# A change to a kernel

A Trainium2 kernel in Tile. Each change is traced through the code before it is run; then its result is given, and at the end why.

## The inputs

The reference program's inputs, by name, type and shape:

~~~text
x: float32 [4, 512, 512]
ctx_1024: float32 [4, 512, 256]
L0_xattn_Wq: float32 [128, 256]
L0_xattn_bq: float32 [128]
L0_xattn_Wk: float32 [128, 256]
L0_xattn_bk: float32 [128]
L0_ffn_ln1_w: float32 [512]
L0_ffn_ln2_w: float32 [512]
L0_ffn_wq: float32 [512, 2048]
L0_ffn_wk: float32 [512, 2048]
L0_ffn_wv: float32 [512, 2048]
L0_ffn_wo: float32 [2048, 512]
L0_ffn_gate_w: float32 [16, 512]
L0_ffn_eg_w: float32 [16, 352, 512]
L0_ffn_eu_w: float32 [16, 352, 512]
L0_ffn_ed_w: float32 [16, 512, 352]
L0_ffn_sg_w: float32 [704, 512]
L0_ffn_su_w: float32 [704, 512]
L0_ffn_sd_w: float32 [512, 704]
~~~

## The kernel

This version passes the check below. Parts that the changes do not touch are left out, as marked.

~~~python
import math
from contextlib import ExitStack
import concourse.bass as bass
import concourse.tile as tile
from concourse import mybir
from concourse.masks import make_identity
from concourse._compat import with_exitstack
F16 = mybir.dt.float16
F32 = mybir.dt.float32
I32 = mybir.dt.int32
U32 = mybir.dt.uint32
AF = mybir.ActivationFunctionType
ALU = mybir.AluOpType
AX = mybir.AxisListType
P = 128
B, S, D = 4, 512, 512
T = B * S
C = D // P
NT = S // P
CC = 256 // P
H, HD = 16, 128
G = 8
HG = H // G
GW = HG * HD
E, K, I = 16, 6, 352
SI = 704
G2 = 2 * I
IP = 3 * P
SR = SI - 5 * P
LB = T // P
CAP = 832
STEPS, DC = (3, 10), 32
CAPS = [CAP - DC * sum(r >= s for s in STEPS) for r in range(E)]
OFFS = [1 + sum(CAPS[:r]) for r in range(E + 1)]
FB = min(CAPS) // P
CUT = FB // 2 * P
CW = CAP - CUT
HB = 64
ON = 60
ROWS = E * T + 1
WS = 256.0
HS = 16.0
VS = 64.0
PS = 4096.0
GS = 8.0
LAG = 1
MLAG = 2
PSC = 1.0 / (HS * WS)
@with_exitstack
def xattn_moe_block_kernel(ctx: ExitStack, tc: tile.TileContext, x, xT, ctxT, wqkx, bqk, ln1, ln2,
                           wqk, wv, wo, gate, ew0, ew1, ed, sgu, sd, out, stop=None):
    nc = tc.nc
    const = ctx.enter_context(tc.tile_pool(name="const", bufs=1))
    hpool = ctx.enter_context(tc.tile_pool(name="hpool", bufs=4))
    dram = ctx.enter_context(tc.tile_pool(name="dram", bufs=1, space=bass.MemoryType.DRAM))
    psum = ctx.enter_context(tc.tile_pool(name="psum", bufs=1, space=bass.MemoryType.PSUM))
    NB = dict(a=3, s=3, w=2)
    def bank(tag, name):
        return psum.tile([P, 512], F32, tag=tag, name=name, bufs=NB[tag])
    pin = tc.keep_in_program_order
    def split(hi, lo, src, scale):
        return (nc.scalar.activation(hi, src, AF.Copy, scale=scale),
                nc.vector.scalar_tensor_tensor(lo, src, scale, hi, ALU.mult, ALU.subtract))
    def split1(hi, lo, src, eng=nc.vector):
        return (nc.scalar.activation(hi, src, AF.Copy),
                eng.tensor_tensor(lo, src, hi, ALU.subtract))
    def mm3(o, terms, start=True, stop=True, hold=None):
        n = len(terms)
        for j, (lh, ll, rh, rl) in enumerate(terms):
            ins = nc.tensor.matmul(o, lh, rh, start=start and j == 0, stop=False)
            if hold and j == 0:
                after(ins, hold)
            nc.tensor.matmul(o, lh, rl, start=False, stop=False)
            ins = nc.tensor.matmul(o, ll, rh, start=False, stop=stop and j == n - 1)
        return ins
    def flip(o, i):
        return nc.sync.dma_start_transpose(out=o, in_=i)
    def after(ins, first):
        tc.add_manual_dep(ins.ins, first.ins.name,
                          mybir.DependencyInfo(mybir.DependencyClass.NoSync, mybir.DependencyReason.DATA),
                          reason="order on the queue")
    mhalf = const.tile([P, NT], F32, name="mhalf")
    nc.vector.memset(mhalf, -0.5)
    def rsqrt(o, v, eps):
        n = o.shape[1]
        nc.vector.tensor_scalar(o, v, eps, None, ALU.add)
        return nc.gpsimd.tensor_tensor(o, o, mhalf[:, :n], ALU.pow)
    ident = const.tile([P, P], F32, name="ident")
    make_identity(nc, ident)
    tri = const.tile([P, P], F32, name="tri")
# ... lines 91 to 93 left out
    causal = const.tile([P, S], F32, name="causal")
    nc.vector.memset(causal, 0.0)
    nc.vector.tensor_scalar(causal[:, S - P:], tri, -1e9, None, ALU.mult)
    su = const.tile([P, P], F16, name="su")
    nc.vector.tensor_copy(su, tri)
    onesm = const.tile([P, P], F16, name="onesm")
    nc.vector.memset(onesm, 1.0)
    ioi = const.tile([P, E], I32, name="ioi")
    nc.gpsimd.iota(ioi, pattern=[[1, E]], base=0, channel_multiplier=0)
    ioe = const.tile([P, E], F32, name="ioe")
    nc.vector.tensor_copy(ioe, ioi)
    kp1 = const.tile([P, K], F32, name="kp1")
    nc.vector.tensor_scalar(kp1, ioe[:, :K], 1.0, None, ALU.add)
    ebase = const.tile([P, E], F32, name="ebase")
    nc.vector.tensor_scalar(ebase, ioe, float(T), 1.0, ALU.mult, ALU.add)
    iopi = const.tile([P, 1], I32, name="iopi")
    nc.gpsimd.iota(iopi, pattern=[[0, 1]], base=0, channel_multiplier=1)
    iop = const.tile([P, 1], F32, name="iop")
    nc.vector.tensor_copy(iop, iopi)
    hid_d = [dram.tile([P, NT, D], F32, name=f"hid_d{b}") for b in range(B)]
    x1_d = [dram.tile([P, NT, D], F32, name=f"x1_d{b}") for b in range(B)]
    wqk_d = [dram.tile([P, 2048], F16, name=f"wqk_d{h}") for h in range(H)]
    wv_d = [dram.tile([P, 8 * GW], F16, name=f"wv_d{g}") for g in range(G)]
    wo_d = [dram.tile([P, 2 * HG * D], F16, name=f"wo_d{g}") for g in range(G)]
    xs_d = dram.tile([ROWS, 2 * D], F16, name="xs_d")
    r_d = [dram.tile([P, NT, D], F32, name=f"r_d{b}") for b in range(B)]
    y_d = dram.tile([OFFS[E], D], F32, name="y_d")
    yo_d = dram.tile([ROWS, D], F32, name="yo_d")
    cw = const.tile([P, B * NT, K], F32, name="cw")
    tid = const.tile([P, B * NT, K], F32, name="tid")
    slot = const.tile([P, B * NT, K], F32, name="slot")
    slotu = const.tile([P, B * NT, K], U32, name="slotu")
    macc = const.tile([P, E], F16, tag="macc", name="macc0", bufs=3)
    nc.vector.memset(macc, 0.0)
    scat = []
    zz = {}
# ... lines 130 to 132 left out
    rp = rctx.enter_context(tc.tile_pool(name="rp", bufs=1, reuse_waits="tile"))
    h2ps = {}
    bctx = ctx.enter_context(ExitStack())
    def bpool(name, bufs=2, stack=None):
        return (stack or bctx).enter_context(tc.tile_pool(name=name, bufs=bufs, reuse_waits="tile"))
    actx = ctx.enter_context(ExitStack())
    ap_ = actx.enter_context(tc.tile_pool(name="ap", bufs=1, side="right", reuse_waits="tile"))
    at_ = actx.enter_context(tc.tile_pool(name="at", bufs=2, side="right", reuse_waits="tile"))
    asm = actx.enter_context(tc.tile_pool(name="asm", bufs=4, side="right", reuse_waits="tile"))
# ... lines 142 to 149 left out
    def feed(b):
        return nc.gpsimd if b > 1 else nc.sync
    def ctx_load(b):
        t = stg.tile([P, 1024], F32, tag="st", name="ct32").rearrange("p (c s) -> p c s", c=CC)
        feed(b).dma_start(t, ctxT[b])
        return t
    zero = causal[:, :S // 2].bitcast(F16)
    def warm(n, first=None):
        ps = bank("w", "warm")
        for _ in range(n):
            ins = nc.tensor.matmul(ps, onesm, zero, start=True, stop=True)
            if first:
                after(ins, first)
    warm(10)
    ct0 = ctx_load(0)
    wx32 = at_.tile([P, 2 * CC * P], F32, tag="f", name="wx32")
    nc.sync.dma_start(wx32, wqkx.rearrange("p a c d -> p (a c d)"))
    wxp = ap_.tile([P, 2, 2 * CC * P], F16, name="wxp")
    split(wxp[:, 0], wxp[:, 1], wx32, WS)
    bx = ap_.tile([P, 2], F32, name="bx")
    nc.sync.dma_start(bx, bqk)
    ln1b = ap_.tile([P, D], F32, name="ln1b")
    early_st, x2s = {}, {}
    def xattn(b):
        ct32 = ctx_load(b) if b else ct0
        def turned(j):
            t = (stg if b else wg).tile([P, 1024], F32, tag="st" if b else "wo", name="xT32")
            feed(b).dma_start(t, xT[b, j])
            return t
        if b == 0:
            xT32 = [turned(j) for j in range(2)]
        xt = (ap_ if b else x2p).tile([P, NT, D], F32, tag="xt" if b else "x2", name=f"xt{b}")
        feed(b).dma_start(xt, x[b].rearrange("(t p) d -> p t d", p=P))
        if b == 0:
            nc.sync.dma_start(ln1b, ln1.partition_broadcast(P))
            for nm, src in (("wqk0", wqk[0]), ("wv0", wv[0])):
                t = vp.tile([P, NT, 2, GW], F16, tag="vt", name=f"{nm}_st")
                early_st[nm] = t.rearrange("p t a d -> p (t a d)").bitcast(F32)
                nc.sync.dma_start(early_st[nm], src)
        ctp = ap_.tile([P, 2, CC, S], F16, tag="lnp", name="ctp")
        for j, ins in enumerate(split(ctp[:, 0], ctp[:, 1], ct32, HS)):
            if b == 1:
                after(ins, zz["calm"][j])
        spare = dict(pm=[(he, "pe3"), (xp, "h2"), (he, "pe3"), (xp, "x1t")],
                     pn=[(hq, "qk0"), (hq, "qk1"), (he, "pn3"), (rp, "h2p")], hh=[(he, "pn3"), (rp, "h2p")])
        spare.update(hu=spare["pm"], qf=spare["pm"])
        used = {}
        def tmp(nm, dt):
            n = 1024 if dt is F16 else S
            if b:
                return at_.tile([P, n], dt, tag="h" if dt is F16 else "f", name=nm)
            i = used[nm] = used.get(nm, -1) + 1
            pool, tag = spare[nm][i % len(spare[nm])]
            return pool.tile([P, n], dt, tag=tag, name=nm, bufs={"h2": 1, "x1t": 1, "h2p": 4}.get(tag))
        def pair(t):
            return t, t[:, :S], t[:, S:]
        def wide(nm):
            return (ap_ if b else ht).tile([P, 2 * C, S], F16, tag=nm if b else "pt", name=f"{nm}{b}")
        lnp = None if b else wide("lnp")
        ptp = wide("ptp")
        rs = asm.tile([P, NT], F32, name="rs4", bufs=2)
        nb = asm.tile([P, NT], F32, name="nb4", bufs=2)
        def stats():
            mv = asm.tile([P, NT, 2], F32, name="mvs", bufs=2)
            for m in range(NT):
                st = asm.tile([P, 6], F32, name="st")
                ins = nc.vector.bn_stats(st, xt[:, m, :])
                if b < 2:
                    after(ins, zz["hh", 0] if b else zz["sm", 0][1])
                nc.vector.bn_aggr(mv[:, m, :], st)
            ins = nc.vector.tensor_scalar(rs, mv[:, :, 1], 1e-5, PS * PS, ALU.add, ALU.mult)
# ... lines 221 to 226 left out
        def center(t):
            nc.gpsimd.tensor_scalar(xt[:, t, :], xt[:, t, :], nb[:, t:t + 1], None, ALU.add)
        def turn(j, t):
            hi, lo = (lnp[:, o + 2 * j:o + 2 * j + 2, :].rearrange("p c s -> p (c s)") for o in (0, C))
            ins = nc.scalar.activation(hi, t, AF.Copy)
            if b == 0:
                after(ins, zz["qf"])
            nc.gpsimd.tensor_tensor(lo, t, hi, ALU.subtract)
        qk = []
        for a in range(2):
            ps = bank("a", f"xq{b}_{a}")
            w0 = [a * CC * P + c * P for c in range(CC)]
            zz["xq"] = mm3(ps, [(wxp[:, 0, w0[c]:w0[c] + P], wxp[:, 1, w0[c]:w0[c] + P],
                      ctp[:, 0, c, :], ctp[:, 1, c, :]) for c in range(CC)],
                hold=zz["xm", 0, 3] if b == 1 and a >= 1 else None)
            t = ap_.tile([P, 2, S], F16, name=f"xqk{a}")
            qf = tmp("qf", F32)
            nc.scalar.activation(t[:, 0], ps, AF.Identity, bias=bx[:, a:a + 1], scale=PSC)
            zz["qf"] = nc.scalar.activation(qf, ps, AF.Identity, bias=bx[:, a:a + 1], scale=PSC)
            nc.vector.tensor_tensor(t[:, 1], qf, t[:, 0], ALU.subtract)
            qk.append(t)
        if b == 0:
            warm(8, zz["xq"])
# ... lines 250 to 254 left out
        for m in range(NT):
# ... lines 256 to 265 left out
            ps = bank("s", f"en{b}_{m}")
            last = mm3(ps, [(qk[0][:, 0, ml], qk[0][:, 1, ml], qk[1][:, 0], qk[1][:, 1])])
            nm = asm.tile([P, 1], F32, name="nm")
            ins = nc.vector.tensor_reduce(nm, ps, AX.X, ALU.max, negate=True)
            if b == 1:
                after(ins, zz["hh", 0])
            pm = tmp("pm", F32)
            sm = asm.tile([P, 1], F32, name="sm")
            nc.scalar.activation(pm, ps, AF.Exp, bias=nm, accum_out=sm)
            rc = asm.tile([P, 1], F32, name="rc")
            nc.vector.reciprocal(rc, sm)
            nc.vector.tensor_scalar(rc, rc, PS, None, ALU.mult)
            pn, hi, lo = pair(tmp("pn", F16))
            zz["sm", b] = split(hi, lo, pm, rc)
            zz["ptp", b] = flip(ptp[:, :, ml], pn)
            yield
        if b == 0:
            stats()
            after(nc.vector.tensor_scalar(ln1b, ln1b, HS, None, ALU.mult), zz["calm"][1])
            for t in range(NT):
                center(t)
            warm(22, last)
        if b < 2:
            x2s[b] = x2p.tile([P, NT, D], F32, tag="x2", name="x2")
        hT[b] = hpool.tile([P, 2 * C, S], F16, tag="hT", name=f"hT{b}")
        for t in range(NT):
            ps = bank("w", f"xm{b}_{t}")
            tl = slice(t * P, (t + 1) * P)
            xv = xt[:, t, :]
            zz["xm", b, t] = mm3(ps, [(lnp[:, c, tl], lnp[:, C + c, tl], ptp[:, c], ptp[:, C + c]) for c in range(C)])
            nc.vector.scalar_tensor_tensor(xv, ps, rs[:, t:t + 1], xv, ALU.mult, ALU.add)
            q = nc.gpsimd if b else nc.sync
            q.dma_start(x1_d[b][:, t, :], xv)
            st = asm.tile([P, 6], F32, name="st")
            nc.vector.bn_stats(st, xv)
            mv = asm.tile([P, 2], F32, name="mv")
            nc.vector.bn_aggr(mv, st)
            r2 = asm.tile([P, 2], F32, name="r2")
            nc.vector.tensor_scalar(r2[:, 0:1], mv[:, 1:2], 1e-5, None, ALU.add)
            nc.vector.tensor_scalar(r2[:, 1:2], mv[:, 1:2], 1.0 + 1e-6, 1e-11, ALU.mult, ALU.add)
            nc.gpsimd.tensor_tensor(r2, r2, mhalf[:, :2], ALU.pow)
            hu = tmp("hu", F32)
            nc.vector.scalar_tensor_tensor(hu, xv, mv[:, 0:1], ln1b, ALU.subtract, ALU.mult)
            yield
            nb = asm.tile([P, 1], F32, name="nb")
            nc.vector.scalar_tensor_tensor(nb, mv[:, 0:1], -1.0, r2[:, 0:1], ALU.mult, ALU.mult)
            hd = x2s[b][:, t] if b < 2 else tmp("hd", F32)
            nc.gpsimd.tensor_scalar(hd, xv, r2[:, 0:1], nb, ALU.mult, ALU.add)
            if b >= 2:
                q.dma_start(hid_d[b][:, t, :], hd)
            if stop == "A":
                nc.sync.dma_start(out[b, tl], hd)
            yield
            hh, hi, lo = pair(tmp("hh", F16))
            zz["hh", b] = split(hi, lo, hu, r2[:, 1:2])[1]
            zz["hT", b] = flip(hT[b][:, :, tl], hh)
            yield
    if stop == "A":
        for b in range(B):
            for _ in xattn(b):
                pass
        return
    bg = [xattn(b) for b in range(B)]
    def step(b, n=1):
        for _ in range(n):
            next(bg[b], None)
    step(0, 99)
    ln2b = const.tile([P, D], F32, name="ln2b")
    nc.sync.dma_start(ln2b, ln2.partition_broadcast(P))
    after(nc.vector.tensor_scalar(ln2b, ln2b, HS, None, ALU.mult), zz["calm"][1])
    zrow = xp.tile([1, D], F32, tag="x1t", name="zrow", bufs=1)
    nc.vector.memset(zrow, 0.0)
    nc.gpsimd.dma_start(y_d[0:1, :], zrow)
    nc.gpsimd.dma_start(yo_d[0:1, :], zrow)
    g32 = const.tile([P, C * E], F32, name="g32")
    nc.sync.dma_start(g32, gate)
    gtp = const.tile([P, 2, C, E], F16, name="gtp")
    gtf = gtp.rearrange("p a c e -> p a (c e)")
    for j, ins in enumerate(split(gtf[:, 0], gtf[:, 1], g32, WS)):
        after(ins, zz["calm"][j])
    step(1, 1 + 2 * NT)
    shx = {}
    def shared_pool():
        actx.close()
        sp = ctx.enter_context(tc.tile_pool(name="sp", bufs=1, side="right", reuse_waits="tile"))
        shx["p"] = ctx.enter_context(tc.tile_pool(name="ac0", bufs=1, side="right", reuse_waits="tile"))
        shw = shx["w"] = sp.tile([P, 2, C * 2 * SI], F16, name="shw")
        sdw = shx["d"] = sp.tile([P, 2, 6 * D], F16, name="sdw")
        for j in range(0, C * 2 * SI, 1024):
            pieces.append((shw[:, :, j:min(j + 1024, C * 2 * SI)], sgu[:, j:min(j + 1024, C * 2 * SI)]))
        for j in range(0, 6 * D, 1024):
            pieces.append((sdw[:, :, j:j + 1024], sd[:, j:j + 1024]))
    held, partner, seen, soon = {}, {}, set(), {}
    def wqk_of(b, h, behind=None):
        return fetch(b, h // HG, wp, "wqk", 1024, wqk[h], wqk_d[h], f"wqk{h}", behind)
    def wv_of(b, g, behind=None):
        return fetch(b, g, wg, "wv", C * GW, wv[g], wv_d[g], f"wv{g}", behind)
    def wo_of(b, g, behind=None):
        return fetch(b, g, wg, "wo", HG * D, wo[g], wo_d[g], f"wo{g}", behind)
    def fetch(b, g, pool, tag, n, src, scr, nm, behind=None):
        if behind and (nm not in seen or nm in soon):
            return
        if held.get(nm, (None,))[0] == (b, g):
            return None if behind else held.pop(nm)[1]
        w = soon.pop(nm, None)
        if w is None:
            w = pool.tile([P, 2, n], F16, tag=tag, name=f"{nm}_{b}")
            if nm in seen:
                ins = nc.scalar.dma_start(w.rearrange("p a n -> p (a n)"), scr)
                if behind:
                    after(ins, behind)
        if behind:
            soon[nm] = w
            return
        if (b, g) in partner:
            held[nm] = partner[b, g], w
        if nm in seen:
            return w
        seen.add(nm)
        first = nm in early_st
        if first:
            st_ = early_st[nm]
        else:
            st_ = stg.tile([P, 1024], F32, tag="st", name=f"{nm}_st")
            q = nc.sync if nm == "wqk1" else nc.gpsimd
            ins = q.dma_start(st_[:, :n], src)
            if nm == "wqk1":
                after(ins, zz["hT", 0])
        for j, ins in enumerate(split(w[:, 0], w[:, 1], st_[:, :n], WS)):
            if first:
                after(ins, zz["nb"] if j else zz["calm"][0])
        ins = (nc.sync if nm == "wqk0" else nc.gpsimd).dma_start(scr, w.rearrange("p a n -> p (a n)"))
        if nm != "wqk0":
            zz["pad"] = ins
        if nm == "wqk0":
            after(ins, zz["ptp", 0])
        return w
    pieces = []
    loaded = []
    def shared_weights():
        if loaded:
            dst, st_ = loaded.pop()
            for ins in split(dst[:, 0], dst[:, 1], st_, WS):
                pin(ins)
            if not pieces:
                nc.vector.tensor_copy(dst[SR:, 0, D:], dst[:SR, 1, D:])
        if pieces:
            dst, src = pieces.pop(0)
            n = src.shape[1]
            st_ = stg.tile([P, 1024], F32, tag="st", name="shst")[:, :n]
            pin(nc.gpsimd.dma_start(st_, src))
            loaded.append((dst, st_))
    mark = const.tile([1, 1], F16, name="mark")
    def pace(src):
        ins = nc.gpsimd.tensor_copy(mark, src)
        if "rrs" in zz:
            after(ins, zz["rrs"])
        for s in scats:
            after(ins, s)
        scats[:] = [ins]
    def scatter(n):
        while scat and n:
            tt, k = scat.pop(0)
            ins = nc.gpsimd.indirect_dma_start(
                out=xs_d, out_offset=bass.IndirectOffsetOnAxis(ap=slotu[:, tt, k:k + 1], axis=0),
                in_=h2ps[tt], in_offset=None)
            tc.declare_no_dep(ins.ins, group="scat", reason="the slots differ")
            tc.add_to_no_dep_group("scat", ins.ins)
            if scats:
                after(ins, scats[0])
            scats.append(ins)
            n -= 1
    scats = []
    def pad_rows(e):
        r = e * T + CAP + 1 - 3 * HB
        dst = xs_d[r:r + 3 * HB, :].rearrange("r d -> (r d)").rearrange("(p a n) -> p a n", p=P, a=2)
        src = causal[:, :S - P].bitcast(F16).unsqueeze(1).to_broadcast([P, 2, 2 * (S - P)])
        after(nc.gpsimd.dma_start(dst, src), zz["pad"])
    def route1(b, x2):
        ms = bsm.tile([P, NT], F32, name="rms")
        for t in range(NT):
            sq = (he.tile([P, D], F16, tag="pe1", name="rsq") if b == B - 1 else
                  xp.tile([P, D], F16, tag="h2", name="rsq", bufs=1))
            nc.scalar.activation(sq, x2[:, t, :], AF.Square, scale=1.0 / math.sqrt(D),
                                 accum_out=ms[:, t:t + 1])
        rr = bsm.tile([P, NT], F32, name="rrs")
        zz["rrs"] = rsqrt(rr, ms, 1e-6)
        h2T[b] = hpool.tile([P, 2 * C, S], F16, tag="hT", name=f"h2T{b}")
        for t in range(NT):
            tt = b * NT + t
            tl = slice(t * P, (t + 1) * P)
            h2 = (he.tile([P, D], F32, tag="pe3", name="h2") if b == B - 1 else
                  xp.tile([P, D], F32, tag="h2", name="h2", bufs=1))
            nc.vector.scalar_tensor_tensor(h2, x2[:, t, :], rr[:, t:t + 1], ln2b, ALU.mult, ALU.mult)
            h2p = h2ps[tt] = rp.tile([P, 2 * D], F16, tag="h2p", name="h2p", bufs=4)
            split1(h2p[:, :D], h2p[:, D:], h2, nc.vector if b == B - 1 else nc.gpsimd)
            zz["flip"] = flip(h2T[b][:, :, tl], h2p)
            if b < B - 1:
                rest.append((b, t, x2))
        if b == B - 1:
            pace(h2p[0:1, D:D + 1])
            for t, x1t in enumerate(x1s):
                after(nc.gpsimd.tensor_tensor(x1t, x1t, x2[:, t, :], ALU.add), scats[0])
                nc.gpsimd.dma_start(r_d[b][:, t, :], x1t)
    x1s = []
    def last_residual(b):
        for t, (pool, tag) in enumerate([(he, "pn3"), (he, "pn3"), (xp, "x1t"), (xp, "h2")]):
            x1t = pool.tile([P, D], F32, tag=tag, name="x1t", **({} if pool is he else dict(bufs=1)))
            nc.gpsimd.dma_start(x1t, x1_d[b][:, t, :])
            x1s.append(x1t)
    rest = []
    def rest_step():
        if rest:
            b, t, x2 = rest.pop(0)
            x1t = xp.tile([P, D], F32, tag="x1t", name="x1t", bufs=1)
            ins = nc.gpsimd.dma_start(x1t, x1_d[b][:, t, :])
            for s in scats[-1:]:
                after(ins, s)
            nc.gpsimd.tensor_tensor(x1t, x1t, x2[:, t, :], ALU.add)
            nc.gpsimd.dma_start(r_d[b][:, t, :], x1t)
    def route2(b):
        lg = bank("s", f"lg{b}")
        for t in range(NT):
            tl = slice(t * P, (t + 1) * P)
            n = 0
            for c in range(C):
                for a in range(2):
                    for e in range(2):
                        ins = nc.tensor.matmul(lg[:, t * E:(t + 1) * E], h2T[b][:, a * C + c, tl], gtp[:, e, c, :],
                                               start=n == 0, stop=n == 15)
                        if b == B - 1 and n == 0:
                            after(ins, zz["gu"])
                        n += 1
        bs = slice(b * NT, (b + 1) * NT)
        lgv = lg[:, :NT * E].rearrange("p (t e) -> p t e", e=E)
        mx = rp.tile([P, NT], F32, name="gmx", bufs=1)
        nc.vector.tensor_reduce(mx, lgv, AX.X, ALU.max)
        pr = rp.tile([P, NT, E], F32, name="gpr", bufs=1)
        nc.vector.tensor_tensor(pr, lgv, mx.unsqueeze(2).to_broadcast([P, NT, E]), ALU.subtract)
        zz["exp"] = nc.scalar.activation(pr, pr, AF.Exp, scale=PSC)
        sm = rp.tile([P, NT], F32, name="gsm", bufs=1)
        nc.vector.tensor_reduce(sm, pr, AX.X, ALU.add)
        rc = rp.tile([P, NT], F32, name="grc", bufs=1)
        nc.vector.reciprocal(rc, sm)
        nc.vector.tensor_tensor(pr, pr, rc.unsqueeze(2).to_broadcast([P, NT, E]), ALU.mult)
        v8 = rp.tile([P, NT, 8], F32, name="v8", bufs=1)
        i8 = rp.tile([P, NT, 8], U32, name="i8", bufs=1)
# ... lines 513 to 515 left out
        sv = rp.tile([P, NT], F32, name="gsv", bufs=1)
        nc.vector.tensor_reduce(sv, v8[:, :, :K], AX.X, ALU.add)
        rv = rp.tile([P, NT], F32, name="grv", bufs=1)
        nc.vector.reciprocal(rv, sv)
        ix = rp.tile([P, NT, K], F32, name="ix", bufs=1)
        nc.vector.tensor_copy(ix, i8[:, :, :K])
        oh = rp.tile([P, NT * K, E], F32, name="oh", bufs=1)
# ... lines 523 to 525 left out
        mf = rp.tile([P, NT, E], F32, name="mf", bufs=1)
        nc.vector.tensor_reduce(mf, oh.rearrange("p (t k) e -> p t e k", k=K), AX.X, ALU.add)
        mm = rp.tile([P, NT, E], F16, name="mm", bufs=1)
        nc.vector.tensor_copy(mm, mf)
        cs = mf
        for sft in (1, 2, 4, 8):
            nx = rp.tile([P, NT, E], F32, name="rcs", bufs=2)
# ... lines 533 to 537 left out
        zz[b] = oh, mm, cs, pr
    def route3(b):
# ... lines 540 to 543 left out
        for t in range(NT):
            o = rk[:, t * E:(t + 1) * E]
            ins = nc.tensor.matmul(o, su, mm[:, t, :], start=True, stop=False)
            if b == B - 1:
                after(ins, zz["gu"])
            nc.tensor.matmul(o, onesm, macc, start=False, stop=True)
            m2 = const.tile([P, E], F16, tag="macc", name=f"macc{b}_{t}", bufs=3)
            nc.gpsimd.tensor_tensor(m2, macc, mm[:, t, :], ALU.add)
            macc = m2
        rb = rp.tile([P, NT, E], F32, name="rb", bufs=1)
# ... lines 554 to 556 left out
        w4 = rp.tile([P, NT * K, E], F32, name="w4", bufs=1)
# ... lines 558 to 568 left out
        for t in range(NT):
            for k in range(K):
                scat.append((b * NT + t, k))
    vts, aos, qks, pts = {}, {}, {}, {}
    def values(b, g):
        hb = hT[b]
        wvt = wv_of(b, g).rearrange("p a (c d) -> p a c d", c=C)
        vt = vts[b, g] = vp.tile([P, NT, 2, GW], F16, tag="vt", name="vt")
        for t2 in range(0, NT, 2):
# ... lines 578 to 580 left out
            for t in range(t2, t2 + 2):
                tl = slice(t * P, (t + 1) * P)
                mm3(ps[:, t - t2], [(hb[:, c, tl], hb[:, C + c, tl], wvt[:, 0, c], wvt[:, 1, c])
                                    for c in range(C)])
            split(vt[:, t2:t2 + 2, 0], vt[:, t2:t2 + 2, 1], ps, VS * PSC)
    def queries(b, h):
        hb = hT[b]
        wt = wqk_of(b, h).rearrange("p l (a c d) -> p l a c d", a=2, c=C)
        qk = qks[b, h] = []
        pss = [bank("a", f"qk{b}_{h}_{a}") for a in range(2)]
        w = S // 2 if b == h == 0 else S
        for j in range(0, S, w):
# ... lines 593 to 597 left out
        for a, ps in enumerate(pss):
            t = hq.tile([P, 2, S], F16, tag=f"qk{a}", name=f"qkt{a}")
            zz["qk"] = split(t[:, 0], t[:, 1], ps, PSC * (4.0 / math.sqrt(HD) if a == 0 else 0.25))[0]
            qk.append(t)
    def scores(b, h):
        qk = qks[b, h]
        pt = pts[b, h] = ht.tile([P, 2 * NT, S], F16, tag="pt", name="pt")
        for t in range(NT):
# ... lines 606 to 611 left out
            if t == 0:
                low, ps = ps[:, P:], ps[:, :P]
            nc.tensor.matmul(ps[:, :w], qk[0][:, 0, tl], qk[1][:, 0, :w], start=True, stop=False)
            nc.tensor.matmul(ps[:, :w], qk[0][:, 0, tl], qk[1][:, 1, :w], start=False, stop=False)
            nc.tensor.matmul(ps[:, :w], qk[0][:, 1, tl], qk[1][:, 0, :w], start=False, stop=True)
            nm = bsm.tile([P, 1], F32, name="bnm")
            pe = he.tile([P, w], F32, tag=f"pe{t}", name=f"pe{t}")
            nc.vector.tensor_tensor_reduce(pe, ps[:, :w], causal[:, S - w:], -1.0, 3e38, ALU.add, ALU.min, nm)
            sm = bsm.tile([P, 1], F32, name="bsum")
            nc.scalar.activation(pe, pe, AF.Exp, bias=nm, scale=-1.0, accum_out=sm)
            rc = bsm.tile([P, 1], F32, name="brc")
            nc.vector.reciprocal(rc, sm)
            nc.vector.tensor_scalar(rc, rc, PS, None, ALU.mult)
            pn = he.tile([P, 2 * w], F16, tag=f"pn{t}", name=f"pn{t}")
            pv = pn.rearrange("p (k a q) -> p k a q", a=2, q=P)
            split(pv[:, :, 0], pv[:, :, 1], pe.rearrange("p (k q) -> p k q", q=P), rc)
            flip(pt[:, :2 * (t + 1), tl], pn)
    def attend(b, h):
        g, hh = divmod(h, HG)
        vt, pt = vts[b, g], pts[b, h]
        if hh == 0:
            aos[b, g] = vp.tile([P, HG, 2, S], F16, name="ao")
        ao = aos[b, g]
        pv = bank("w", f"av{b}_{h}")
        hl = slice(hh * HD, (hh + 1) * HD)
        for k in range(NT):
            mm3(pv[:, k * P:], [(vt[:, k, 0, hl], vt[:, k, 1, hl], pt[:, 2 * k, k * P:],
                                 pt[:, 2 * k + 1, k * P:])], start=k == 0, stop=k == NT - 1)
        zz["ao"] = split(ao[:, hh, 0], ao[:, hh, 1], pv, 1.0 / PS)[0]
    def project(b, g):
        if b not in x2s:
            x2s[b] = x2p.tile([P, NT, D], F32, tag="x2", name="x2")
            nc.gpsimd.dma_start(x2s[b], hid_d[b])
        ao, x2 = aos[b, g], x2s[b]
        wot = wo_of(b, g).rearrange("p a (c d) -> p a c d", c=HG)
        for t in range(NT):
            tl = slice(t * P, (t + 1) * P)
            ps = bank("w", f"wo{b}_{g}_{t}")
            mm3(ps, [(ao[:, j, 0, tl], ao[:, j, 1, tl], wot[:, 0, j], wot[:, 1, j]) for j in range(HG)])
            nc.vector.scalar_tensor_tensor(x2[:, t, :], ps, 1.0 / (VS * WS), x2[:, t, :], ALU.mult, ALU.add)
    accs = {}
    def residual(b):
        if b not in accs:
            pool = hpool if b else shx["p"]
            accs[b] = pool.tile([P, NT, D], F32, tag="hT", name=f"acc{b}")
            nc.sync.dma_start(accs[b], r_d[b])
        return accs[b]
    def gate_up(b, hid, tmp):
        shw = shx["w"]
        hs = []
        for ic in range(6):
            R = P if ic < 5 else SR
            h = hid(ic)
            hs.append(h)
            def proj(ps, a):
                o0 = ic * 8 * P + a * C * P
                zz["gu"] = mm3(ps, [(shw[:, 0, o0 + c * P:o0 + (c + 1) * P], shw[:, 1, o0 + c * P:o0 + (c + 1) * P],
                          h2T[b][:, c], h2T[b][:, C + c]) for c in range(C)])
# ... lines 670 to 684 left out
    def store(tt, acc):
        nc.sync.dma_start(out[tt // NT, (tt % NT) * P:(tt % NT + 1) * P, :], acc)
    def shared_down(b, hs, last=False, tick=lambda src: None):
        sdw = shx["d"]
# ... lines 689 to 701 left out
    def early_hid(ic):
        if ic % 3 == 0:
            t = ht.tile([P, 2 * NT, S], F16, tag="pt", name="hs0")
            halves.append(t.rearrange("p (i a) s -> p i a s", a=2))
        return halves[-1][:, ic % 3]
    early = gate_up(0, early_hid,
                    lambda: stg.tile([P, 1024], F32, tag="st", name="sg0")[:, :S])
    NH = B * H
    path = [(0, 0), (0, 1)]
    for b in range(0, B, 2):
        path += [(b + i, g) for g in range(2, G) for i in range(2)]
        path += [(b + i, g) for g in range(2) for i in range(1, 3) if b + i < B]
    partner.update((p, q) for p, q in zip(path, path[1:]) if p[1] == q[1])
    heads = [(b, g * HG + j) for b, g in path for j in range(HG)]
    ends = [max(i for i, (b, _) in enumerate(heads) if b == j) + LAG + 1 for j in range(B)]
    opened = set()
    left = {b: G for b in range(B)}
    agenda = {}
    ready = []
    bring = iter([j for j in range(2, B) for _ in range(5 * NT + 1)])
    for n in range(NH + LAG + 1):
        if n < NH:
            b, h = heads[n]
            if b not in opened:
                opened.add(b)
                step(b, 99)
                if b == B - 1:
                    shared_pool()
            parts = [queries(b, h)]
            if h % HG == 0:
                parts.append(values(b, h // HG))
            if n == 0:
                parts.reverse()
                for p in parts:
                    next(p)
            for p in parts:
                for _ in p:
                    pass
            if n + HG < NH:
                b, h = heads[n + HG]
                wqk_of(b, h, zz["qk"])
                if h % HG == 0:
                    wv_of(b, h // HG, zz["qk"])
        m = n - LAG
        if n == NH:
            last_residual(B - 1)
        if n >= NH:
            for ic in range(3 * (n - NH), 3 * (n - NH) + 3):
                hs0 = next(early)
                if scat:
                    pace(hs0[ic][0:1, 0, 0:1])
                    scatter(-(-len(scat) // (6 - ic)))
        if ready:
            b, g = ready.pop()
            project(b, g)
            left[b] -= 1
            if not left[b]:
                route1(b, x2s[b])
                agenda[n + 2] = agenda[n + 3] = b
                if stop == "B":
                    nc.sync.dma_start(out[b].rearrange("(t p) d -> p t d", p=P), x2s[b])
        if n < NH:
            scores(*heads[n])
        if 0 <= m < NH:
            b, h = heads[m]
            attend(b, h)
            if h % HG == HG - 1:
                ready.append((b, h // HG))
                wo_of(b, h // HG, zz["ao"])
        if n in agenda and n < NH:
            b = agenda[n]
            if n + 1 in agenda:
                route2(b)
            else:
                route3(b)
        if m > 0 and (rest or scat):
            pace(aos[heads[m - 1][0], heads[m - 1][1] // HG][0:1, heads[m - 1][1] % HG, 1, 0:1])
        rest_step()
        if scat and n < NH:
            scatter(-(-len(scat) // (min(x for x in ends if x > n) - n + (4 if n > NH - 3 else 0))))
        shared_weights()
        if H // 2 <= n < H // 2 + E:
# ... lines 784 to 793 left out
    st2 = ctx.enter_context(tc.tile_pool(name="st2", bufs=2, side="right", reuse_waits="tile"))
    def up(b):
        return gate_up(b, lambda ic: st2.tile([P, 2, S], F16, name="hs", bufs=6), lambda: st2.tile([P, S], F32, name="sgt"))
    def drip(n, src):
        if scat:
            pace(src)
            scatter(n)
# ... lines 801 to 808 left out
    cnt = const.tile([P, E], F32, name="cnt")
    nc.vector.tensor_copy(cnt, cps[:, :E])
    key = rp.tile([P, E], F32, tag="gmx", name="key", bufs=1)
    nc.vector.scalar_tensor_tensor(key, cnt, float(E), ioe, ALU.mult, ALU.subtract)
    sq = rp.tile([P, E, E], F32, tag="w4", name="sq", bufs=1)
    nc.vector.tensor_tensor(sq, key.unsqueeze(1).to_broadcast([P, E, E]),
                            key.unsqueeze(2).to_broadcast([P, E, E]), ALU.is_gt)
    rank = const.tile([P, E], F32, name="rank")
# ... lines 817 to 820 left out
    whof = rp.tile([P, E], F32, tag="gsm", name="whof", bufs=1)
    nc.vector.tensor_reduce(whof, sq, AX.X, ALU.add)
    who = const.tile([1, E], I32, name="who")
    nc.vector.tensor_copy(who, whof[0:1, :])
    def shrink(o, r, n, t):
        nc.vector.tensor_scalar(o, r, float(STEPS[0]), float(-DC), ALU.is_ge, ALU.mult)
        for s_ in STEPS[1:]:
            nc.vector.tensor_scalar(t, r, float(s_), float(-DC), ALU.is_ge, ALU.mult)
            nc.vector.tensor_tensor(o, o, t, ALU.add)
        return o
# ... lines 831 to 833 left out
    residual(2)
    after(zz["exp"], zz["silu", 1, 1])
    rctx.close()
    xin = ctx.enter_context(tc.tile_pool(name="xin", bufs=3, reuse_waits="tile"))
    mw = ctx.enter_context(tc.tile_pool(name="mw", bufs=2, reuse_waits="tile"))
    mp = ctx.enter_context(tc.tile_pool(name="mp", bufs=2, reuse_waits="tile"))
    ms1 = ctx.enter_context(tc.tile_pool(name="ms1", bufs=1, reuse_waits="tile"))
    GA = G2 - HB
    NA = C * GA
    def part(dsts, src, n, order=None):
        st_ = mw.tile([P, IP * 4], F32, tag="est", name="est", bufs=3)
        src(st_[:, :n])
        o = 0
        for hi, lo in dsts:
            w = math.prod(hi.shape[1:])
            v = st_[:, o:o + w]
            if len(hi.shape) == 3:
                v = v.rearrange("p (a b) -> p a b", a=hi.shape[1])
            for j, ins in enumerate(split(hi, lo, v, WS)):
                if order == 0:
                    pin(ins)
                elif order == 1:
                    after(ins, zz["acc", 2] if j else zz["hs", 2][0])
            o += w
    def weights(load, order=None):
        wt = mw.tile([P, 2, NA], F16, name="wt")
        wb = mw.tile([P, C, 2, HB], F16, name="wb")
        dt = mw.tile([P, 2, 3 * D], F16, name="dt")
        for j in range(2):
            cl, ca = slice(j * 2, j * 2 + 2), slice(j * 2 * GA, (j + 1) * 2 * GA)
            part([(wt[:, 0, ca], wt[:, 1, ca]), (wb[:, cl, 0], wb[:, cl, 1])],
                 lambda o, j=j: load(o, (ew0, ew1)[j]), 2 * G2, order)
        part([(dt[:, 0], dt[:, 1])], lambda o: load(o, ed), 3 * D, order)
        return wt, wb, dt
    here = {}
    def seat(r):
        here[r] = nc.values_load(who[0:1, r:r + 1], engines=[mybir.EngineType.SP], min_val=0, max_val=E - 1)
    def ranked_weights(r):
        def load(dst, src):
            nc.sync.dma_start(dst, src[bass.ds(here[r] * P, P), :])
        return weights(load, r)
    NL = LB - FB
    thr = ms1.tile([P, NL], F32, name="thr")
    after(nc.vector.tensor_scalar(thr, ioe[:, FB:], float(P), None, ALU.mult), zz["hs", 1][1])
    cape, ct = (ms1.tile([P, E], F32, name=nm) for nm in ("cape", "capt"))
    nc.vector.tensor_scalar(cape, shrink(cape, rank, E, ct), float(CAP), None, ALU.add)
    gt = ms1.tile([P, E, NL], F32, name="gt")
# ... lines 881 to 883 left out
    mt = ms1.tile([P, E], F32, name="mt")
    nc.vector.tensor_reduce(mt, gt, AX.X, ALU.add)
    cs = mt
    for sft in (1, 2, 4, 8):
        nx = ms1.tile([P, E], F32, name=f"cs{sft}")
# ... lines 889 to 891 left out
    tot = ms1.tile([1, 1], I32, name="tot")
    nc.vector.tensor_copy(tot, cs[0:1, E - 1:E])
    fl = ms1.tile([P, E], F32, name="fl")
    nc.vector.tensor_scalar(fl, cs, iop, None, ALU.is_le)
    ex = ms1.tile([P, 1], F32, name="ex")
    nc.vector.tensor_reduce(ex, fl, AX.X, ALU.add)
    nc.vector.tensor_tensor(fl, fl, mt, ALU.mult)
    eb = ms1.tile([P, 1], F32, name="eb")
    nc.vector.tensor_reduce(eb, fl, AX.X, ALU.add)
    ri = ms1.tile([P, 1], F32, name="ri")
# ... lines 902 to 905 left out
    def spread(v, base, nm):
        dg = ms1.tile([P, P], F16, tag="dg", name=nm + "d")
        nc.vector.tensor_scalar(dg, ident, v, None, ALU.mult)
        wps = bank("s", nm + "p")
        nc.tensor.matmul(wps[:, :P], onesm, dg, start=True, stop=True)
        wf = ms1.tile([P, P], F32, tag="wf", name=nm + "f")
        nc.vector.tensor_scalar(wf, wps[:, :P], float(P), iop, ALU.mult, ALU.add)
        w = ms1.tile([P, P], U32, name=nm)
        nc.vector.tensor_scalar(w, wf, base, None, ALU.add)
        return w
# ... lines 916 to 918 left out
    def rows_in(e, h):
        lo, n = h * CUT, CAPS[e] - CUT if h else CUT
        t = xts[e, h] = xin.tile([P, 2 * C, n], F16, tag="xT", name="xT")
        flip(t, xs_d[bass.ds(here[e] * T + (1 + lo), n), :])
    seat(0)
    nxt = ranked_weights(0)
# ... lines 925 to 930 left out
    N = B * NT * K
    sf, tf = (v.rearrange("p t k -> p (t k)") for v in (slot, tid))
    rk, lt, rt, yr = (ms1.tile([P, N], F32, name=nm) for nm in ("rkk", "rlt", "rrt", "ryr"))
    yru = ms1.tile([P, B * NT, K], U32, name="yru")
    yrc = ms1.tile([P, B * NT, K], U32, name="yrc")
    nc.vector.scalar_tensor_tensor(rk, tf, -float(T), sf, ALU.mult, ALU.add)
    n = NT * K
    for b in range(B):
        oh = mp.tile([P, CW], F32, tag="sg", name="roh")[:, :n * E].rearrange("p (n e) -> p n e", e=E)
        ts = slice(b * n, (b + 1) * n)
        after(nc.vector.tensor_tensor(oh, tf[:, ts].unsqueeze(2).to_broadcast([P, n, E]),
                                      ioe.unsqueeze(1).to_broadcast([P, n, E]), ALU.is_equal), zz["hs", 1][1])
        nc.vector.tensor_tensor(oh, oh, rank.unsqueeze(1).to_broadcast([P, n, E]), ALU.mult)
# ... lines 944 to 948 left out
    cc = mp.tile([P, CW], F32, tag="sg", name="rcc")[:, :N]
    ct2 = mp.tile([P, CW], F32, tag="hf", name="rct")[:, :N]
# ... lines 951 to 955 left out
    ng, m8 = (ms1.tile([P, B * NT, 8], F32, name=nm) for nm in ("yng", "ym8"))
    after(nc.vector.memset(ng, -1e6), zz["hs", 1][1])
    yv = yr.rearrange("p (t k) -> p t k", k=K)
    nc.vector.tensor_scalar(ng[:, :, :K], yv, -1.0, None, ALU.mult)
# ... lines 960 to 963 left out
    cws = ms1.tile([P, B * NT, K], F32, name="cws")
    for b in range(B):
        eq = mp.tile([P, CW], F32, tag="sg", name="req")[:, :n * K].rearrange("p (t j k) -> p t j k", j=K, k=K)
# ... lines 967 to 971 left out
    RI = (P, P, I - 2 * P)
    pend = []
    count = [0]
    def gate_up_rows(wt, wb, xT, w, half, tick=lambda: None):
# ... lines 976 to 978 left out
        hT = mp.tile([P, 3, 2 * CW], F16, name="hT_e")
        m = w - half
        def cut(ic, R, hf):
            nc.scalar.activation(hT[:R, ic, :w], hf, AF.Copy)
            nc.vector.tensor_tensor(hT[:R, ic, w + half:2 * w], hf[:, :m], hT[:R, ic, :m], ALU.subtract)
            if half:
                nc.vector.tensor_tensor(hT[:R, ic, w:w + half], hf[:, m:], hT[:R, ic, m:w], ALU.subtract)
        for ic in range(2):
# ... lines 987 to 991 left out
            sg = mp.tile([P, CW], F32, name="sg")[:, :w]
            nc.scalar.activation(sg, pg, AF.Silu, scale=PSC)
            hf = mp.tile([P, CW], F32, name="hf")[:, :w]
# ... lines 995 to 1005 left out
        M, Q = P // 2, P // 4
        hf = mp.tile([P, CW], F32, name="hf")[:, :w]
        sa = mp.tile([P, CW], F32, name="sg")[:, :w]
        nc.scalar.activation(sa[M:], pa[:M], AF.Silu, scale=PSC)
        nc.vector.scalar_tensor_tensor(hf[:M], pa[M:], GS * PSC, sa[M:], ALU.mult, ALU.mult)
        sb = mp.tile([P, D], F32, tag="sb", name="sb")[:, :w]
# ... lines 1012 to 1018 left out
    def down_rows(dt, hT, lo, n, ll, put):
        ps = bank("s", f"y{lo}")
        yt = mp.tile([P, D], F32, name="yt")
        if n == P:
            mm3(ps, [(hT[:R, ic, lo:lo + P], hT[:R, ic, ll:ll + P],
                      dt[:R, 0, ic * D:(ic + 1) * D], dt[:R, 1, ic * D:(ic + 1) * D]) for ic, R in enumerate(RI)])
            nc.scalar.activation(yt, ps, AF.Copy, scale=1.0 / (GS * WS))
        else:
            for ic, R in enumerate(RI):
                for a in range(2):
                    nc.tensor.matmul(ps[:2 * n], hT[:R, ic, lo:lo + 2 * n], dt[:R, a, ic * D:(ic + 1) * D],
                                     start=ic == a == 0, stop=ic == 2 and a == 1)
            y2 = mp.tile([P, D], F32, tag="sb", name="y2")
            nc.scalar.activation(y2[:n], ps[n:2 * n], AF.Copy, scale=1.0 / (GS * WS))
            nc.vector.scalar_tensor_tensor(yt[:n], ps[:n], 1.0 / (GS * WS), y2[:n], ALU.mult, ALU.add)
        put(yt[:n])
    def flush(tick=lambda: None):
        while pend:
            down_rows(*pend.pop(0))
            tick()
    def expert(wd, e):
        wt, wb, dt = wd
        def put(r):
            return lambda yt: nc.sync.dma_start(y_d[r:r + yt.shape[0], :], yt)
        for h in range(2):
            w = CAPS[e] - CUT if h else CUT
            half = w % P
            hT = gate_up_rows(wt, wb, xts.pop((e, h)), w, half, tick)
            flush(tick)
            for lo in range(0, w, P):
                pend.append((dt, hT, lo, min(P, w - lo), w + half + lo, put(OFFS[e] + h * CUT + lo)))
            yield
    def extra(o):
        def load(dst, src):
            nc.gpsimd.indirect_dma_start(out=dst, out_offset=None, in_=src,
                                         in_offset=bass.IndirectOffsetOnAxis(ap=wix[:, o:o + 1], axis=0))
        wt, wb, dt = weights(load)
        xg = mp.tile([P, 2 * D], F16, name="xg", bufs=1)
        nc.gpsimd.indirect_dma_start(out=xg, out_offset=None, in_=xs_d,
                                     in_offset=bass.IndirectOffsetOnAxis(ap=xix[:, o:o + 1], axis=0))
        xT = xin.tile([P, 2 * C, P], F16, tag="xT", name="xTo")
        flip(xT, xg)
        hT = gate_up_rows(wt, wb, xT, P, 0)
        def put(yt):
            nc.gpsimd.indirect_dma_start(out=yo_d, out_offset=bass.IndirectOffsetOnAxis(ap=xix[:, o:o + 1], axis=0),
                                         in_=yt, in_offset=None)
# ... lines 1065 to 1069 left out
    def place():
        i = ring["n"] % ring["w"]
        if i == 0:
            ring["t"] = ring["new"]()
        ring["n"] += 1
        return ring["t"][:, i]
    def lookahead(new, w, keep):
        ring.update(n=0, w=w, new=new, keep=keep)
    def gather():
        k, idx, wgt, src, tt = todo.pop(0)
        yg = place()
        nc.gpsimd.indirect_dma_start(out=yg, out_offset=None, in_=src,
                                     in_offset=bass.IndirectOffsetOnAxis(ap=idx[:, tt, k:k + 1], axis=0))
        gathered.append((k, tt, wgt, yg))
        add(ring["keep"])
    def add(keep):
        while len(gathered) > keep:
            k, tt, wgt, yg = gathered.pop(0)
            acc = residual(tt // NT)[:, tt % NT]
            pin(nc.vector.scalar_tensor_tensor(acc, yg, wgt[:, tt, k:k + 1], acc, ALU.mult, ALU.add))
            if k == K - 1 and tt not in late:
                store(tt, acc)
    def gather_all(keep=None):
        while todo:
            gather()
        if keep is not None:
            add(keep)
    def want(k, idx, wgt, src):
        todo.extend((k, idx, wgt, src, tt) for tt in range(B * NT))
    def tick():
        left = ring["steps"]
        ring["steps"] = max(left - 1, 1)
        for _ in range(-(-len(todo) // left)):
            gather()
    lookahead(lambda: st2.tile([P, 1, D], F32, tag="hs", name="yg", bufs=6), 1, 5)
    ring["steps"] = 1
    for e in range(E):
        wd = nxt
        for h, _ in enumerate(expert(wd, e)):
            if h == 0 and e > E - K:
                gather_all()
                want(e - (E - K) - 1, yrc, cws, y_d[:OFFS[e], :])
# ... lines 1112 to 1119 left out
    lookahead(lambda: xin.tile([P, 3, D], F32, tag="xT", name="yg"), 3, 7)
# ... lines 1121 to 1136 left out
def _pc(a, n):
    return a.reshape(n, 128, -1).transpose(1, 0, 2)
def host_layout(i):
# ... lines 1140 to 1151 left out
    r["wv"] = g("wv").reshape(C, P, G, GW).transpose(2, 1, 0, 3)
    r["wo"] = g("wo").reshape(G, HG, P, D).transpose(0, 2, 1, 3)
    for n in ("wqk", "wv", "wo"):
        r[n] = r[n].reshape(r[n].shape[0], P, -1)
# ... lines 1156 to 1160 left out
    r["ew0"], r["ew1"] = np.concatenate([egu[..., :G2 - 64].reshape(2, E * P, -1),
                                         egu[..., G2 - 64:].reshape(2, E * P, -1)], 2)
    ed = np.pad(g("ed_w").transpose(0, 2, 1), ((0, 0), (0, IP - I), (0, 0)))
    r["ed"] = ed.reshape(E, 3, P, D).transpose(0, 2, 1, 3).reshape(E * P, 3 * D)
    sg, su = (_pc(g(n).T, C) for n in ("sg_w", "su_w"))
# ... lines 1166 to 1170 left out
_OUTS = [((B, S, D), "float32")]
def kernel(**inputs):
# ... lines 1173 to 1179 left out
    for name, a in host_layout(inputs).items():
        arrays[f"in_{name}_dram"] = a
        args.append(nc.dram_tensor(f"in_{name}_dram", a.shape, _mybir.dt.from_np(a.dtype), kind="ExternalInput").ap())
    for i, (shape, dtype) in enumerate(_OUTS):
        dt = _mybir.dt.from_np(_np.dtype(dtype))
        args.append(nc.dram_tensor(f"out_{i}_dram", shape, dt, kind="ExternalOutput").ap())
# ... lines 1186 to 1190 left out
~~~

## The check

Each version is built for the chip and then run in the instruction-level simulator with its race detector on. The run must end, and the outputs must be finite and agree with the reference within bounds. A version can fail by a data race, a semaphore race, a deadlock, NaN or inf, wrong values, a read of memory that it has not written, or a refusal by the build. The simulator fills memory that was never written with NaN and refuses most reads of bytes that still belong to an earlier tile. Tile gives a tile its slot at its first write; tiles of one tag take their slots in the order in which the code first writes them, while other ready work may be reordered; a deadlock over slots is found when the kernel is built. The race detector takes semaphore waits and drains, with what follows from them, as order. Queue order serves between TensorE's matmuls and transposes, except in the row-tile case below; on another engine it does not order a compute instruction's write after an earlier compute instruction's read, whatever the distance. It also counts as data races, when nothing orders them, two engines on one PSUM bank and 32-partition quadrant, reads included; two matmuls from different row tiles of one tiling mode into one bank and quadrant; and two Pool instructions in which different Q7 cores both read or both write the same 16 partitions, the cores being counted from each operand's start partition. A wait on an engine's compute instruction covers its earlier compute instructions. Most reads of SBUF or PSUM bytes last written under another tensor's name are refused, padding included.

## Change 1, to the kernel above

~~~diff
--- before.py
+++ after.py
@@ -294,8 +294,8 @@
             xv = xt[:, t, :]
             zz["xm", b, t] = mm3(ps, [(lnp[:, c, tl], lnp[:, C + c, tl], ptp[:, c], ptp[:, C + c]) for c in range(C)])
             nc.vector.scalar_tensor_tensor(xv, ps, rs[:, t:t + 1], xv, ALU.mult, ALU.add)
-            q = nc.gpsimd if b else nc.sync
-            q.dma_start(x1_d[b][:, t, :], xv)
+            if b == 0:
+                nc.sync.dma_start(x1_d[b][:, t, :], xv)
             st = asm.tile([P, 6], F32, name="st")
             nc.vector.bn_stats(st, xv)
             mv = asm.tile([P, 2], F32, name="mv")
@@ -312,12 +312,14 @@
             hd = x2s[b][:, t] if b < 2 else tmp("hd", F32)
             nc.gpsimd.tensor_scalar(hd, xv, r2[:, 0:1], nb, ALU.mult, ALU.add)
             if b >= 2:
-                q.dma_start(hid_d[b][:, t, :], hd)
+                nc.gpsimd.dma_start(hid_d[b][:, t, :], hd)
             if stop == "A":
                 nc.sync.dma_start(out[b, tl], hd)
             yield
             hh, hi, lo = pair(tmp("hh", F16))
-            zz["hh", b] = split(hi, lo, hu, r2[:, 1:2])[1]
+            first, zz["hh", b] = split(hi, lo, hu, r2[:, 1:2])
+            if b:
+                after(nc.scalar.dma_start(x1_d[b][:, t, :], xv), first)
             zz["hT", b] = flip(hT[b][:, :, tl], hh)
             yield
     if stop == "A":
@@ -388,18 +390,22 @@
         else:
             st_ = stg.tile([P, 1024], F32, tag="st", name=f"{nm}_st")
             q = nc.sync if nm == "wqk1" else nc.gpsimd
-            ins = q.dma_start(st_[:, :n], src)
+            zz["pad"] = ins = q.dma_start(st_[:, :n], src)
             if nm == "wqk1":
                 after(ins, zz["hT", 0])
         for j, ins in enumerate(split(w[:, 0], w[:, 1], st_[:, :n], WS)):
             if first:
                 after(ins, zz["nb"] if j else zz["calm"][0])
-        ins = (nc.sync if nm == "wqk0" else nc.gpsimd).dma_start(scr, w.rearrange("p a n -> p (a n)"))
-        if nm != "wqk0":
-            zz["pad"] = ins
         if nm == "wqk0":
-            after(ins, zz["ptp", 0])
+            after(nc.sync.dma_start(scr, w.rearrange("p a n -> p (a n)")), zz["ptp", 0])
+        else:
+            unsaved.append((scr, w, zz["n"]))
         return w
+    unsaved = []
+    def save(behind):
+        if unsaved and unsaved[0][2] < zz["n"]:
+            scr, w, _ = unsaved.pop(0)
+            after(nc.scalar.dma_start(scr, w.rearrange("p a n -> p (a n)")), behind)
     pieces = []
     loaded = []
     def shared_weights():
@@ -720,6 +726,7 @@
     ready = []
     bring = iter([j for j in range(2, B) for _ in range(5 * NT + 1)])
     for n in range(NH + LAG + 1):
+        zz["n"] = n
         if n < NH:
             b, h = heads[n]
             if b not in opened:
@@ -737,11 +744,15 @@
             for p in parts:
                 for _ in p:
                     pass
+            save(zz["qk"])
             if n + HG < NH:
                 b, h = heads[n + HG]
                 wqk_of(b, h, zz["qk"])
                 if h % HG == 0:
                     wv_of(b, h // HG, zz["qk"])
+            b, h = heads[n]
+            if h % HG == HG - 1:
+                wo_of(b, h // HG, zz["qk"])
         m = n - LAG
         if n == NH:
             last_residual(B - 1)
@@ -765,9 +776,9 @@
         if 0 <= m < NH:
             b, h = heads[m]
             attend(b, h)
+            save(zz["ao"])
             if h % HG == HG - 1:
                 ready.append((b, h // HG))
-                wo_of(b, h // HG, zz["ao"])
         if n in agenda and n < NH:
             b = agenda[n]
             if n + 1 in agenda:
~~~

### Trace

1. Hunks in order.
 - Hunk 1: the `x1_d[b]` store stays on sync for b = 0 and leaves gpsimd for b ≥ 1. It touches `xt` (tag "xt", pool `ap_`, bufs=1) and DRAM `x1_d`.
 - Hunk 2: `hid_d` is stored through `nc.gpsimd` by name. The `x1_d` store for b ≥ 1 moves to ScalarE's queue behind `first`, the hi half of the `hh` split.
 - Hunk 3: `zz["pad"]` becomes the weight load instead of the scratch store. The scratch stores (except `wqk0`) go to a list `unsaved`, and `save` issues them on ScalarE's queue in a later trip.
 - Hunk 4: `zz["n"] = n`.
 - Hunk 5: `save(zz["qk"])` is added, and the `wo_of` prefetch moves one trip earlier, behind `zz["qk"]`.
 - Hunk 6: `save(zz["ao"])` is added and the old prefetch is removed.

2. Names. Does anything read `zz["n"]` before it is set? `fetch` is reached from `queries`, `values` and `project` and from the prefetch calls, all inside the head loop, whose first line sets it. `unsaved` is bound long before that loop. `first` in `xattn` is the ScalarE result of `split`, whose tuple is `(nc.scalar.activation, nc.vector...)`; the unpack has two elements. Closed by `return (nc.scalar.activation(hi, src, AF.Copy, scale=scale),`.

3. The moved x1 store. Does `xv` still hold its value? After `scalar_tensor_tensor(xv, ps, ...)` the printed code only reads it (`bn_stats`, `hu`, `hd`). The store reads the same bytes two yields later. The shape is [128, 512] F32 to a DRAM slice of the same dtype, with no cast or accumulate, so it is legal on the ACT queue: the Trainium skill's DMA page ties only those two to GpSimd.

4. Does the longer life of `xt` jam its single slot? The store falls in the segment before the last yield for each t. The next batch's `xt` load must wait for it. Batch 1 is exhausted by `step(b, 99)` at n = 6 and batch 2 at n = 30. `bring` lists all trips of 2 before those of 3. Where `bring` is consumed lies in left-out lines, so its exact trip is unseen. For its data the store itself waits only on `xv`, and it follows an activation on its own queue, so it needs nothing from the next batch. No printed cycle.

5. Readers of `x1_d`: `rest_step` and `last_residual` load it on gpsimd, after `route1(b)`, which follows all projects of b. The store is earlier in the code, so Tile sees the DRAM read after the write, and the change of queue needs a wait that Tile generates.

6. The `unsaved` list by hand. Does it grow, or is a tile needed again before its save?
 - n = 0: `wv0` appended; `wqk0` stored directly.
 - n = 1: `wqk1` appended; `save(qk)` stores `wv0`; `save(ao)` finds `wqk1` with 1 < 1 false.
 - n = 2: `wqk2`, `wv1` appended; stores `wqk1`; the ao call finds `wqk2`, refused.
 - n = 3: `wqk3` appended; stores `wqk2`; `project(0,0)` appends `wo0`; the ao call stores `wv1`.
 - n = 4: `wqk4`, `wv2` appended; stores `wqk3`, then `wo0`.
 - n = 5: `wqk5`, `wo1` appended; stores `wqk4`, then `wv2`.
 - n = 6: `wqk4` comes from `held`; stores `wqk5` and `wo1`.
 - n = 7: `project(0,2)` appends `wo2`; n = 8 stores it.
 - n = 24..28: `wqk14`, `wv7` appended at 24; `wqk15` at 25, where `wqk14` and `wv7` are stored; `wqk15` is stored at 26; `wo7` is appended at 27 and stored at 28.
 The list empties.

7. Are stores before reloads? First reloads are `wqk0` and `wv0` (prefetched at n = 26 for head 28) and `wo0` (n = 29). Their stores were at the start, n = 1 and n = 4. For `wqk4` at b = 1, the prefetch at n = 4 meets `held` and returns None, so unsaved DRAM is not read. Later reloads, `wo7` among them, come tens of trips after.

8. Slots held by pending saves. Could a new tile wait on a tile whose save waits on the new tile? `wqk1` is saved at n = 2, behind `zz["qk"]` of n = 2, which needs `wqk2`. With one slot that would be a cycle. But `held` keeps `wqk4` and `wqk5` alive together (heads 4 to 7), and head 5's queries must run before head 6 reads `wqk4` in this code's order; the passing structure therefore has two slots at least. With two, `wqk2` takes `wqk0`'s slot and `wqk3` takes `wqk1`'s, already saved at n = 2. For `wv`: `wv0` is saved at n = 1, before `wv1` at n = 2; `wv1` at n = 3, before `wv2` at n = 4. `wo0` is saved at 4, before `wo1` at 5; `wo2` at 8, before `wo3` at 11. None of these waits on its successor, even with one slot.

9. The earlier `wo` prefetch. Does it fetch twice or miss a partner? First round: (1,2) ends at n = 7, and the call precedes `project(0,2)` in that trip, so `wo2` is not in `seen`; it returns. Second round: (1,0) ends at 29, so `wo0` enters `soon`; (2,0) ends at 31, before `project(1,0)` pops `soon`. `nm in soon` returns, then the project pops it and sets `held` for (2,0), used at 33. The last group (3,1) prefetches at 63 and projects at 65, the last trip.

10. Slots of tag "wo". At 33, `wo1` is prefetched while `wo0` awaits `project(2,0)` in the same trip: two live tiles. With two slots `wo1` takes `wo7`'s, last read at 29. Pool lines are left out. With one slot the load would wait on `project(2,0)`, which needs `ao` from trip 32 and nothing of the load, so this is delay and no cycle.

11. Engine of the edges. `zz["qk"]` and `zz["ao"]` are both element `[0]` of `split`, ScalarE instructions; the new DMAs are on the same queue and later in the code. `w` is `[P, 2, n]` F16 to `[P, 2n]` F16 scratch: same size, no cast. VectorE writes its lo half; Tile must supply that wait, as it does for any tile reader.

12. `zz["pad"]`: `pad_rows` lies in the n = 8..23 block. By then it names a gpsimd load from an earlier place in the code. The edge only orders the queue; the pad source `causal` is constant, and scatters begin after `route1(0)` at n = 27, so the `xs_d` order is unchanged.

13. Weighing. The riskiest new access is the deferred scratch store, which keeps a weight slot alive behind a later head's activation. It is closed by `unsaved[0][2] < zz["n"]` with two saves a trip, draining each tile before its slot comes round. What remains is the unseen pool depth and the place of `bring`. The forecast is a pass.

Verdict before the run: it passes the check (chance of passing: 86 in 100).

### Result

The version passed the check. It also gave the right result on a Trainium2 chip.

## Why change 1 passed

A near version produced NaN or inf:

~~~text
NonfiniteError: wo_d7_134 has 262144 nan elements, 100%
~~~

From that version to this one:

~~~diff
--- before.py
+++ after.py
@@ -400,10 +400,10 @@
             after(nc.sync.dma_start(scr, w.rearrange("p a n -> p (a n)")), zz["ptp", 0])
         else:
-            unsaved.append((scr, w))
+            unsaved.append((scr, w, zz["n"]))
         return w
     unsaved = []
-    def save(behind, keep):
-        if len(unsaved) > keep:
-            scr, w = unsaved.pop(0)
+    def save(behind):
+        if unsaved and unsaved[0][2] < zz["n"]:
+            scr, w, _ = unsaved.pop(0)
             after(nc.scalar.dma_start(scr, w.rearrange("p a n -> p (a n)")), behind)
     pieces = []
@@ -727,4 +727,5 @@
     bring = iter([j for j in range(2, B) for _ in range(5 * NT + 1)])
     for n in range(NH + LAG + 1):
+        zz["n"] = n
         if n < NH:
             b, h = heads[n]
@@ -744,5 +745,5 @@
                 for _ in p:
                     pass
-            save(zz["qk"], len(parts))
+            save(zz["qk"])
             if n + HG < NH:
                 b, h = heads[n + HG]
@@ -776,5 +777,5 @@
             b, h = heads[m]
             attend(b, h)
-            save(zz["ao"], 1)
+            save(zz["ao"])
             if h % HG == HG - 1:
                 ready.append((b, h // HG))
~~~

The weak point is the deferred scratch store: each of those `scr` tiles must be written before its first reload. In this version `if unsaved and unsaved[0][2] < zz["n"]` releases any entry from an earlier trip, even when it is the only one. The last new name is `wo7`, because `wqk15` enters at n = 25 and `wv7` at n = 24. `project(0, 7)` appends it at n = 27, and `save(zz["qk"])` stores it at n = 28. Group (1, 7) takes its tile from `held`, so the first reload is the prefetch for (2, 7) at n = 57.

The near version tested `len(unsaved) > keep`, with `keep` equal to 1 or `len(parts)`. No call passed less than 1, so the newest entry could not leave once nothing followed it. That entry is `wo7`, and the message names `wo_d7_134`. Its 262144 NaN elements at 100% equal 128 × 2048, the whole `[P, 2 * HG * D]` tile. The deciding rule comes from the check: memory never written holds NaN. The missing store follows from the code.

Because an entry waits for a later trip, its store sits behind an activation of a later trip. Two calls in each head trip after the first still drain the list before the reloads.

The trace in hindsight. The forecast was right. Step 6 decided it: it ran the list to its last entry, "`wo7` is appended at 27 and stored at 28", and found that "The list empties", which is just what fails in the near version. Step 7 put the reloads after the stores. Step 5 is false in one point: `last_residual(B - 1)` is called at n = 64, before `route1(3)` at n = 65, so its loads do not come after `route1`. Its conclusion stands, because the stores of batch 3 have been issued by n = 38, at the latest by `step(b, 99)`. Steps 4, 8, 10 and 12 touch left-out lines: the place where `bring` is consumed, the depths of the weight pools and the block that calls `pad_rows`. The pass settles that these make no deadlock here, though it does not show the depths.

To carry over. When stores are deferred through a list, follow the last entry to its store and compare that trip with its first reload; a release test that always keeps one entry back leaves the final tile unwritten.
